# A change to a kernel

A Trainium2 kernel in raw Bass. Each change is traced through the code before it is run; then its result is given, and at the end why.

## The inputs

From the reference program:

~~~python
kernel_name = 'mk_xattn_seq_d1_seqx_r4_64a91f'
~~~

The reference program's inputs, by name, type and shape:

~~~text
x: float32 [16, 112, 320]
ctx_2048: float32 [16, 375, 512]
fside_S_0: float32 [112]
L0_xattn_W_q: float32 [320, 320]
L0_xattn_W_k: float32 [512, 320]
L0_xattn_W_v: float32 [512, 320]
L0_xattn_W_k_ip: float32 [512, 320]
L0_xattn_W_v_ip: float32 [512, 320]
L0_xattn_W_out: float32 [320, 320]
L0_xattn_b_out: float32 [320]
~~~

## The kernel

This version passes the check below. Parts that the changes do not touch are left out, as marked.

~~~python
import concourse.bass as bass
from concourse import mybir
from concourse.alu_op_type import AluOpType as ALU
from contextlib import ExitStack
F32 = mybir.dt.float32
F16 = mybir.dt.float16
ACT = mybir.ActivationFunctionType
AX = mybir.AxisListType
B, S, C = 16, 112, 320
T, E = 375, 512
NIP = 4
TX = T - NIP
H = 20
DH = C // H
P = 128
# ... lines 16 to 22 stand in the diff
HH = H // 2
VW = DH + 1 + NIP
OW = HH * 2 * VW
EPS = 1e-12
SEM_SCALE = 0.5
W_UP = 64.0
G_DOWN = 1.0 / 64.0
Q_SCALE = DH ** -0.5
NM = 10
PIECE_Q, PIECES_K, PIECES_V, PIECES_G = 0, (1, 2, 3), (5, 7, 9), (4, 6, 8)
# ... lines 33 to 37 left out
MAKE_STEP = {0: (0, 0, 2), **{2 * k - 1 + half: (k, half, half + 1) for k in range(1, NM) for half in range(2)}}
TAKE_STEP = {2 * k + 1: k for k in range(NM)}
NX = EC + 1
PIECES_TEXT, PIECE_X = tuple(range(EC)), EC
SPLIT_STEP = {2: 0, 4: 1, 6: 2, 8: 3, 10: 4}
POOL_PIECES = (2, 3, PIECE_X)
DVE_PIECES = tuple(k for k in range(NX) if k not in POOL_PIECES)
# ... lines 45 to 52 stand in the diff
SOFT = len(SOFT_AT)
# ... lines 54 to 61 stand in the diff
    return START_ORDER.index(k) if a.n == 0 else k
def channels(j):
    return P if j < CC - 1 else CR
class Batch:
    def __init__(self, n, odd, pair):
        self.n, self.odd, self.pair = n, odd, pair
    def next(self):
        return Batch(self.n + 1, 1 - self.odd, self.pair + self.odd)
    def last(self):
        return Batch(self.n - 1, 1 - self.odd, self.pair - (1 - self.odd))
def build(nc, x, x_t, ctx_t, ip, ip_t, mask, w_q, w_k, w_v, w_k_ip, w_v_ip, w_out, b_out, out):
    scratch = nc.dram_tensor("v_ip_scratch", (B * NIP, C), F32, kind="Internal").ap()
    stack = ExitStack()
    with stack:
        def sb(name, shape, dt=F32):
            return stack.enter_context(nc.sbuf_tensor(name, shape, dt))
        def ps(name, shape):
            return stack.enter_context(nc.psum_tensor(name, shape, F32))
        def sem(name):
            return stack.enter_context(nc.semaphore(name))
        ident = sb("ident", [P, P])
        ident_16 = sb("ident_16", [P, P], F16)
# ... lines 84 to 117 left out
        k_hi = sb("k_hi", [P, CC, T], F16)
        k_lo = sb("k_lo", [P, CC, T], F16)
        q_hi = sb("q_hi", [P, CC, 2, S_PAD], F16)
        q_lo = sb("q_lo", [P, CC, 2, S_PAD], F16)
        k_st = [sb(f"k_st{i}", [P, NG, T], F16) for i in range(2)]
        q_st = [sb(f"q_st{i}", [P, NG, 2, S_PAD], F16) for i in range(2)]
        gram_hi = [sb(f"gram_hi{i}", [TC, NT, TX], F16) for i in range(2)]
        gram_lo = [sb(f"gram_lo{i}", [TC, NT, TX], F16) for i in range(2)]
        gram_2hi = sb("gram_2hi", [TC, 2, TX], F16)
# ... lines 127 to 135 stand in the diff
        half_sb = [sb(f"half_sb{i}", [S, 2, OW]) for i in range(2)]
        ip_score = [sb(f"ip_score{i}", [S, H, NIP]) for i in range(2)]
        vals = sb("vals", [S, H, VW])
        rsum = sb("rsum", [S, H])
# ... lines 140 to 151 left out
        ps_pT = ps("ps_pT", [P, 512])
        ps_gram = [ps(f"ps_gram{i}", [P, 512]) for i in range(2)]
        ps_val = ps("ps_val", [P, 512])
        ps_prep = [ps(f"ps_prep{i}", [P, 512]) for i in range(2)]
        s_w = [sem(f"s_w{i}") for i in range(4)]
        s_wq, s_wo, s_ip = sem("s_wq"), sem("s_wo"), sem("s_ip")
        s_small = sem("s_small")
        s_ctx, s_x = sem("s_ctx"), [sem(f"s_x{i}") for i in range(2)]
        s_xt = [sem(f"s_xt{i}") for i in range(2)]
        s_ctx0 = [sem(f"s_ctx0_{e}") for e in range(EC)]
        s_vip_out, s_vip_in = sem("s_vip_out"), sem("s_vip_in")
        s_kst = [sem(f"s_kst{i}") for i in range(2)]
        s_qst = [sem(f"s_qst{i}") for i in range(2)]
        s_store = sem("s_store")
        s_zero, s_const, s_qmask, s_wsplit_hi, s_wsplit_lo = (sem(n) for n in ("s_zero", "s_const", "s_qmask", "s_wsplit_hi", "s_wsplit_lo"))
        s_wk_last = sem("s_wk_last")
        s_pool_set, s_fill, s_ipsq, s_ipdiag = sem("s_pool_set"), sem("s_fill"), sem("s_ipsq"), sem("s_ipdiag")
        s_setup_pe, s_setup_ev = sem("s_setup_pe"), sem("s_setup_ev")
        s_prep, s_prep_hi, s_prep_lo, s_part_lo = sem("s_prep"), sem("s_prep_hi"), sem("s_prep_lo"), sem("s_part_lo")
        s_split_hi, s_split_lo, s_split_pool = sem("s_split_hi"), sem("s_split_lo"), sem("s_split_pool")
# ... lines 172 to 179 stand in the diff
        s_fin_exp, s_attn_hi = sem("s_fin_exp"), sem("s_attn_hi")
        s_text_out, s_fin, s_fin_ev = sem("s_text_out"), sem("s_fin"), sem("s_fin_ev")
        SETUP_BANKS = (ps_prep[0], ps_gram[0], ps_gram[1])
        block = stack.enter_context(nc.Block())
        def reached(eng, s, value):
            if not (isinstance(value, int) and value <= 0):
                eng.wait_ge(s, value)
# ... lines 187 to 190 left out
        def load_rows(eng, dst, src, s):
            eng.dma_start(dst[:, 0:CC - 1, 0:C], src[0:(CC - 1) * P, :].rearrange("(c p) n -> p c n", p=P)).then_inc(s, 16)
            eng.dma_start(dst[0:CR, CC - 1, 0:C], src[(CC - 1) * P:C, :]).then_inc(s, 16)
# ... lines 194 to 198 left out
        def q_restack(odd, terms):
            return restack(q_st[odd], (q_hi, q_hi, q_lo, q_lo), terms)
        def k_restack(odd, terms):
            return restack(k_st[odd], (k_hi, k_lo, k_hi, k_lo), terms)
        @block.sync
        def _(sp):
            def load_ctx(a):
                sp.wait_ge(s_split_hi, NX * (a.n - 1) + PIECES_TEXT[-1] + 1)
                sp.wait_ge(s_split_lo, len(DVE_PIECES) * a.n)
                sp.wait_ge(s_split_pool, len(POOL_PIECES) * a.n - 1)
                sp.dma_start(ctx_sb[:, :, :], ctx_t[a.n, :, :].rearrange("(c p) t -> p c t", p=P)).then_inc(s_ctx, 16)
            def load_xt(a):
                reached(sp, s_split_hi, NX * (a.n - 1))
                reached(sp, s_split_pool, len(POOL_PIECES) * (a.n - 1))
                sp.dma_start(xt_sb[a.odd][:, 0:CC - 1, :], x_t[a.n, 0:(CC - 1) * P, :].rearrange("(c p) s -> p c s", p=P)).then_inc(s_xt[a.odd], 16)
                sp.dma_start(xt_sb[a.odd][0:CR, CC - 1, :], x_t[a.n, (CC - 1) * P:C, :]).then_inc(s_xt[a.odd], 16)
# ... lines 215 to 237 stand in the diff
                sp.dma_start(ctx_sb[:, e, :], ctx_t[0, e * P:(e + 1) * P, :]).then_inc(s_ctx0[e], 16)
            sp.wait_ge(s_zero, 1)
            load_xt(Batch(0, 0, 0))
            sp.dma_start(ip_rows[:, :], ip[:, :]).then_inc(s_ip, 16)
            sp.dma_start(ip_T[:, :, :], ip_t.rearrange("(c p) n -> p c n", p=P)).then_inc(s_ip, 16)
            load_context_weight(sp, 2)
            load_context_weight(sp, 1)
            load_xt(Batch(1, 1, 0))
            load_ctx(Batch(1, 1, 0))
            load_context_weight(sp, 3)
            sp.dma_start(bias_sb[:, :], b_out.partition_broadcast(S)).then_inc(s_small, 16)
            sp.dma_start(mask_sb[:, :], mask.rearrange("(s a) -> s a", a=1)).then_inc(s_small, 16)
            sp.wait_ge(s_const, 3)
            stack_q(Batch(0, 0, 0), (0, 1))
# ... lines 252 to 267 stand in the diff
            for x_ in xt_sb:
                nc.gpsimd.memset(x_[:, CC - 1, :], 0.0)
            nc.gpsimd.memset(wq_sb[:, 0:CC - 1, C:CC * P], 0.0)
# ... lines 271 to 273 left out
            nc.gpsimd.memset(ident[:, :], 0.0)
# ... lines 275 to 283 left out
            for t_ in (*text_hi, *text_lo):
                nc.gpsimd.memset(t_[:, :, T:T_PAD], 0.0)
            for t_ in (q_hi, q_lo, pT_hi, pT_lo):
                nc.gpsimd.memset(t_[:, :, :, S:S_PAD], 0.0)
            for t_ in (kip_hi, kip_lo):
                nc.gpsimd.memset(t_[:, CC - 1, :, :], 0.0)
            nc.gpsimd.memset(ident_16[:, :], 0.0).then_inc(s_fill, 1)
            pool.wait_ge(s_fill, 3)
            nc.gpsimd.affine_select(out=ident_16[:, :], in_=ident_16[:, :], compare_op=ALU.not_equal, fill=1.0,
                                    base=0, pattern=[[-1, P]], channel_multiplier=1).then_inc(s_const, 1)
# ... lines 294 to 300 stand in the diff
            nc.gpsimd.memset(vip_diag[:, :, :], 0.0).then_inc(s_pool_set, 1)
            def residual(a):
                pool.wait_ge(s_x[a.odd], 16 * (a.pair + 1))
                reached(pool, s_fin_ev, NF * (a.n - 1))
                nc.gpsimd.tensor_tensor(x_bias[a.odd][:, :], x_sb[a.odd][:, :], bias_sb[:, :], ALU.add).then_inc(s_xbias, 1)
            def batch_k_ip(a):
                reached(pool, s_kst[1 - a.odd], 256 * (a.last().pair + 1))
                for k_, ip in ((k_hi, kip_hi), (k_lo, kip_lo)):
                    last = nc.gpsimd.tensor_copy(k_[:, :, TX:T], ip[:, :, :, bass.ds(a.n, 1)].rearrange("p c n a -> p c (n a)"))
                last.then_inc(s_kip, 1)
# ... lines 311 to 313 left out
            pool.wait_ge(s_pool_set, 1)
            nc.gpsimd.tensor_tensor(ip_norm[:, 2:3], ip_norm[:, 1:2], minus_half[0:B * NIP, 0:1], ALU.pow).then_inc(s_pool_set, 1)
            pool.wait_ge(s_small, 32)
            def split_lo(a, k):
                pool.wait_ge(s_split_hi, NX * a.n + k + 1)
                if k in PIECES_TEXT:
                    hi, lo = (t[a.odd][:, k, 0:T] for t in (text_hi, text_lo))
                    last = nc.gpsimd.tensor_tensor(lo, ctx_sb[:, k, :], hi, ALU.subtract)
# ... lines 322 to 332 stand in the diff
                return nc.gpsimd.tensor_tensor(vals[:, half * HH:(half + 1) * HH, :], o[:, :, 0:VW], o[:, :, VW:2 * VW], ALU.add)
            def inverse_roots(part):
# ... lines 335 to 371 stand in the diff
                        residual(b)
                    if turning and SPLIT_STEP.get(h - 4) in POOL_PIECES:
# ... lines 374 to 380 stand in the diff
            def split3(dst, parts_l, parts_r, chunks, part=None):
                n, total = 0, 3 * chunks
                for c in range(chunks):
                    for a, b_ in ((0, 0), (0, 1), (1, 0)):
                        if part is None or c in part:
                            last = nc.tensor.matmul(dst, parts_l(a, c), parts_r(b_, c), start=(n == 0), stop=(n == total - 1))
# ... lines 387 to 389 left out
            def make(a, k, banks=ps_prep, half0=0, half1=2, at=0):
                bank = banks[place(a, k) % len(banks)]
                text = (text_hi[a.odd], text_lo[a.odd])
                part = range(half0 * EC // 2, half1 * EC // 2)
# ... lines 394 to 400 left out
                if k == PIECE_TURN_G and half0 == 0:
                    pe.wait_ge(s_prep_hi, NM * a.n + place(a, PIECES_G[1]) + 1)
# ... lines 403 to 420 left out
                elif k in PIECES_G:
                    i = PIECES_G.index(k)
                    m, n0 = TROWS[i], i * TC
                    hi, lo = text
# ... lines 425 to 445 left out
            def scores(b, h):
# ... lines 447 to 450 left out
                reached(pe, s_prob, g - 1)
                reached(pe, s_ip_score, g - 1)
                nc.tensor.matmul(ps_score[h % 2][:, 0:T], q_st[b.odd][:, h // 2, h % 2, :], k_st[b.odd][:, h // 2, :],
# ... lines 454 to 499 stand in the diff
                reached(pe, s_fin_ev, NF * f.n + k)
                if k == 0:
                    pe.wait_ge(s_soft, SOFT * (f.n + 1))
                    last = nc.tensor.transpose(bank[0:H * NIP, 0:S], fprob[:, :, :].rearrange("s h n -> s (h n)"), ident[0:S, 0:S])
                elif k == 1:
                    pe.wait_ge(s_vip_in, 16 * H)
                    last = nc.tensor.matmul(bank[0:S, 0:C], fprob_T[:, :], vip_diag[:, f.n, :] if isinstance(f.n, int)
# ... lines 507 to 547 left out
            pe.wait_ge(s_prep_lo, NM)
            pe.wait_ge(s_setup_ev, 4)
            def body(b, prepare, turning, finishing):
                finish_step = FINISH_STEP if prepare else LAST_FINISH_STEP
                for h in range(H):
# ... lines 553 to 558 left out
                    elif prepare:
                        transposes(b.next(), 0)
                    if finishing and h in finish_step:
                        finish(b.last(), finish_step[h], NM * (b.n + 1) + (h // 2 if prepare else 0))
                    products(b, h)
                    if prepare and h in MAKE_STEP:
# ... lines 565 to 570 stand in the diff
        @block.scalar
        def _(act):
            def split_hi(a, k, first=False):
                if k in PIECES_TEXT:
                    if first:
                        act.wait_ge(s_ctx0[k], 16)
                    elif k == 0:
# ... lines 578 to 586 left out
            def make_hi(a, k, banks=ps_prep):
                bank = banks[place(a, k) % len(banks)]
                act.wait_ge(s_prep, NM * a.n + place(a, k) + 1)
# ... lines 590 to 600 left out
                elif k in PIECES_G:
# ... lines 602 to 610 left out
                    last = nc.scalar.activation(val[a.odd][0:m, i, :, DH + 1:VW],
                                                bank[0:m, TX - n0:T - n0].unsqueeze(1).to_broadcast([m, H, NIP]), ACT.Copy, scale=G_DOWN)
                else:
                    i = PIECES_V.index(k)
                    m = TROWS[i]
                    last = nc.scalar.activation(val[a.odd][0:m, i, :, 0:DH], bank[0:m, 0:C].rearrange("p (h d) -> p h d", d=DH),
                                                ACT.Copy, scale=1.0 / W_UP)
                last.then_inc(s_prep_hi, 1)
            def exps(b, h):
# ... lines 620 to 640 stand in the diff
                    reached(act, s_text_out, b.n - 1)
                    reached(act, s_soft, SOFT * (b.n - 2) + SOFT_ARGS)
                nc.scalar.activation(half_sb[b.odd][:, half, :], ps_val[0:S, 0:OW], ACT.Copy).then_inc(s_half, 1)
            def fin_exp(f):
                act.wait_ge(s_soft, SOFT * f.n + SOFT_ARGS)
                reached(act, s_soft, SOFT * f.n)
                nc.scalar.activation(fexp[:, :, :], fused[:, :, :], ACT.Exp).then_inc(s_fin_exp, 1)
            def attn_out(f):
                act.wait_ge(s_fin, NF * f.n + 3)
                nc.scalar.activation(attn_hi[:, :, :].rearrange("p c s -> p (c s)"), ps_prep[1][:, 0:CC * S], ACT.Copy).then_inc(s_attn_hi, 1)
# ... lines 651 to 657 left out
            def split_weight(hi, raw, s, loads):
                act.wait_ge(s, 16 * loads)
                nc.scalar.activation(hi, raw, ACT.Copy, scale=W_UP).then_inc(s_wsplit_hi, 1)
# ... lines 661 to 665 left out
            nc.scalar.activation(wk_last[:, :, 0, :], w_raw[:, :, 0, C - CR:C], ACT.Copy, scale=W_UP).then_inc(s_wk_last, 1)
# ... lines 667 to 672 left out
            act.wait_ge(s_prep_hi, place(start, PIECES_K[-1]) + 1)
            act.wait_ge(s_kip, 1)
            for dst, src in k_restack(0, (0, 2)):
                act.dma_start(dst, src).then_inc(s_kst[0], 16)
            make_hi(start, PIECES_V[0], SETUP_BANKS)
            for k in range(NX):
                split_hi(Batch(1, 1, 0), k)
# ... lines 680 to 696 stand in the diff
                        split_hi(b.next().next(), SPLIT_STEP[h])
                    if finishing and (FINISH_STEP if prepare else LAST_FINISH_STEP).get(h) == 2:
                        attn_out(b.last())
                    if h + 3 < H:
# ... lines 701 to 717 stand in the diff
                act.wait_ge(s_store, 16 * B)
            all_batches(body, tail)
        @block.vector
        def _(dve):
            def low_part(out_, psum, scale, hi):
                return nc.vector.scalar_tensor_tensor(out=out_, in0=psum, scalar=scale, in1=hi, op0=ALU.mult, op1=ALU.subtract)
            def add_part(io, psum, scale):
                return nc.vector.scalar_tensor_tensor(out=io, in0=psum, scalar=scale, in1=io, op0=ALU.mult, op1=ALU.add)
            def split_lo(a, k):
                dve.wait_ge(s_split_hi, NX * a.n + k + 1)
                if k in PIECES_TEXT:
                    hi, lo = (t[a.odd][:, k, 0:T] for t in (text_hi, text_lo))
# ... lines 730 to 733 left out
            def make_lo(a, k, banks=ps_prep):
                bank = banks[place(a, k) % len(banks)]
                dve.wait_ge(s_prep_hi, NM * a.n + place(a, k) + 1)
# ... lines 737 to 751 left out
                elif k in PIECES_G:
# ... lines 753 to 756 left out
                    g, gl, v = gram_hi[a.odd], gram_lo[a.odd], val[a.odd]
                    low_part(gl[0:m, i, n0:n0 + m], bank[0:m, 0:m], G_DOWN, g[0:m, i, n0:n0 + m]).then_inc(s_part_lo, 1)
# ... lines 759 to 767 left out
                else:
                    i = PIECES_V.index(k)
                    m = TROWS[i]
                    last = low_part(val[a.odd][0:m, i, :, VW:VW + DH], bank[0:m, 0:C].rearrange("p (h d) -> p h d", d=DH),
                                    1.0 / W_UP, val[a.odd][0:m, i, :, 0:DH])
                last.then_inc(s_prep_lo, 1)
            def minimum(b, h):
                g = H * b.n + h
# ... lines 776 to 786 stand in the diff
                dve.wait_ge(s_dual, g + 1)
                nc.vector.tensor_tensor_reduce(out=quad_junk[:, h % 2, :], in0=ps_gram[h % 2][0:S, 0:TX], in1=dual[:, h % 2, :], scale=1.0,
                                               scalar=0.0, op0=ALU.mult, op1=ALU.add,
                                               accum_out=quad[b.odd][:, h:h + 1]).then_inc(s_quad, 1)
            def norms(f, k, h0, h1):
                r, n = rsum[:, h0:h1], nrm[:, :, h0:h1]
                if k == 0:
                    return nc.vector.reciprocal(r, vals[:, h0:h1, DH])
                if k == 1:
# ... lines 796 to 809 stand in the diff
                if k:
                    reached(dve, s_soft, SOFT * f.n + k)
                if k < SOFT_NORMS:
                    if k == 0:
# ... lines 814 to 822 stand in the diff
                    last = pair(fused[:, :, :], vals[:, :, DH + 1:VW], over_ip(nrm[:, 0, :]), ALU.mult)
                elif k == 6:
                    inv = ip_inv[:, :, bass.ds(f.n, 1)].rearrange("s n b -> s b n").to_broadcast([S, H, NIP])
                    last = pair(fused[:, :, :], fused[:, :, :], inv, ALU.mult)
                elif k == 7:
                    dve.wait_ge(s_ip_score, H * (f.n + 1))
                    last = pair(fused[:, :, :], fused[:, :, :], ip_score[f.odd][:, :, :], ALU.subtract)
                elif k == 8:
                    last = reduce(fmax[:, 0, :], fused[:, :, :], AX.X, ALU.max)
                elif k == 9:
                    last = pair(fused[:, :, :], fused[:, :, :], over_ip(fmax[:, 0, :]), ALU.subtract)
                elif k == 10:
                    dve.wait_ge(s_fin_exp, f.n + 1)
                    last = reduce(fmax[:, 1, :], fexp[:, :, :], AX.X, ALU.add)
                elif k == 11:
                    last = v.reciprocal(fmax[:, 2, :], fmax[:, 1, :])
                else:
                    reached(dve, s_fin, NF * f.n)
                    last = v.scalar_tensor_tensor(out=fprob[:, :, :], in0=fexp[:, :, :], scalar=mask_sb[:, 0:1], in1=over_ip(fmax[:, 2, :]),
                                                  op0=ALU.mult, op1=ALU.mult)
                last.then_inc(s_soft, 1)
            def finish(f, k):
# ... lines 845 to 848 left out
                elif k == 1:
                    dve.wait_ge(s_text_out, f.n + 1)
                    last = nc.vector.tensor_tensor(attn[:, 0:C], bank[0:S, 0:C], text_out[:, :], ALU.add)
                elif k == 2:
                    dve.wait_ge(s_attn_hi, f.n + 1)
                    hi, lo = (t[:, :, :].rearrange("p c s -> p (c s)") for t in (attn_hi, attn_lo))
# ... lines 855 to 864 left out
            nc.vector.tensor_scalar(q_mask[:, :], q_mask[:, :], -Q_SCALE / W_UP, None, ALU.mult).then_inc(s_qmask, 1)
            for k in range(NX):
                split_lo(start, k)
            def split_weight(n, lo, raw, hi):
                dve.wait_ge(s_wsplit_hi, n + 1)
                low_part(lo, raw, W_UP, hi).then_inc(s_wsplit_lo, 1)
            def copy_q(pieces):
                for dst, src in pieces:
                    nc.vector.tensor_copy(dst, src).then_inc(s_qst[0], 16)
# ... lines 874 to 879 left out
            dve.wait_ge(s_prep_lo, place(start, PIECE_Q) + 1)
# ... lines 881 to 898 left out
            dve.wait_ge(s_prep_lo, place(start, PIECES_K[-1]) + 1)
            dve.wait_ge(s_kip, 1)
            for dst, src in k_restack(0, (3,)):
                nc.vector.tensor_copy(dst, src).then_inc(s_kst[0], 16)
            dve.wait_ge(s_ip, 32)
            nc.vector.tensor_tensor_reduce(out=ip_sq[:, :], in0=ip_rows[:, :], in1=ip_rows[:, :], scale=1.0, scalar=0.0,
                                           op0=ALU.mult, op1=ALU.add, accum_out=ip_norm[:, 0:1]).then_inc(s_chain, 1)
            dve.wait_ge(s_chain, 2)
            nc.vector.tensor_scalar(ip_norm[:, 1:2], ip_norm[:, 0:1], EPS * EPS, None, ALU.max).then_inc(s_ipsq, 1)
            make_lo(start, PIECES_V[0], SETUP_BANKS)
            dve.wait_ge(s_pool_set, 2)
            nc.vector.tensor_scalar(ip_norm[:, 3:4], ip_norm[:, 2:3], SEM_SCALE / G_DOWN, None, ALU.mult).then_inc(s_chain, 1)
            dve.wait_ge(s_chain, 3)
            nc.vector.tensor_scalar(ip_diag[:, :], ident[0:64, 0:64], ip_norm[:, 3:4], None, ALU.mult).then_inc(s_ipdiag, 1)
            for k in range(NX):
                split_lo(Batch(1, 1, 0), k)
            make_lo(start, PIECES_V[1], SETUP_BANKS)
            minimum(start, 0)
            minimum(start, 1)
            dve.wait_ge(s_setup_pe, 2)
            nc.vector.tensor_copy(ip_inv[:, :, :].rearrange("s n b -> s (n b)"), ps_prep[1][0:S, 0:64]).then_inc(s_setup_ev, 1)
# ... lines 920 to 926 stand in the diff
            def body(b, prepare, turning, finishing):
                later = 0 if prepare else SOFT_LATER
                finish_step = FINISH_STEP if prepare else LAST_FINISH_STEP
                def softly(h, place):
                    if finishing and (h - later, place) in SOFT_AT:
                        soft(b.last(), SOFT_AT[h - later, place])
                for h in range(H):
                    if h + 3 < H:
                        minimum(b, h + 3)
                    elif prepare:
# ... lines 937 to 945 stand in the diff
                        finish(b.last(), finish_step[h])
                    softly(h, 1)
                    quadratic(b, h)
# ... lines 949 to 959 stand in the diff
_INS = ['fside_S_0', 'L0_xattn_W_q', 'L0_xattn_W_k', 'L0_xattn_W_v', 'L0_xattn_W_k_ip', 'L0_xattn_W_v_ip',
        'L0_xattn_W_out', 'L0_xattn_b_out']
def kernel(**inputs):
# ... lines 963 to 979 left out
~~~

## The check

Each version is built for the chip and then run in the instruction-level simulator with its race detector on. The run must end, and the outputs must be finite and agree with the reference within bounds. A version can fail by a data race, a semaphore race, a deadlock, NaN or inf, wrong values, a read of memory that it has not written, or a refusal by the build. The simulator fills memory that was never written with NaN and refuses most reads of bytes that still belong to an earlier tile.

## Change 1, to the kernel above

~~~diff
--- before.py
+++ after.py
@@ -16,7 +16,7 @@
 EC = E // P
 CC = (C + P - 1) // P
 CR = C - (CC - 1) * P
-TC = T // 3
+TC = P
 NT = 3
 TROWS = [min(TC, TX - i * TC) for i in range(NT)]
 NG = C // 32
@@ -45,8 +45,11 @@
 NF = 4
 FINISH_STEP = {12: 0, 14: 1, 16: 2, 18: 3}
 LAST_FINISH_STEP = {13: 0, 15: 1, 17: 2, 19: 3}
-VALS_STEP, POW_STEPS, EXP_STEP = 0, (3, 4, 5, 6), 9
-SOFT_AT = {(2, 0): 0, (2, 1): 1, (2, 2): 2, (3, 0): 3,
+HI_SLOTS = LO_SLOTS = 4
+VAL_LATER = 2
+AHEAD_VALS_STEP, AHEAD_NORM_STEPS, AHEAD_POW_STEPS = 13, (14, 15, 16, 17), (18, 19)
+VALS_STEP, POW_STEPS, EXP_STEP = 2, (5, 6), 9
+SOFT_AT = {(3, 1): 0, (3, 2): 1, (4, 0): 2, (4, 1): 3,
            (7, 2): 4, (8, 0): 5, (8, 1): 6, (8, 2): 7, (9, 0): 8, (9, 1): 9,
            (10, 1): 10, (10, 2): 11, (11, 0): 12}
 SOFT_LATER = 1
@@ -54,8 +57,11 @@
 SOFT_NORMS, SOFT_ARGS = 4, 10
 TEXT_OUT_STEP = 8
 K_IP_STEP, RESIDUAL_STEP = 1, 11
-POW_HEADS = H // len(POW_STEPS)
-AHEAD_VALS_STEP, AHEAD_NORM_STEPS, AHEAD_POW_STEPS = 14, (15, 16, 17, 18), (18, 19)
+POWS = len(AHEAD_POW_STEPS) + len(POW_STEPS)
+POW_HEADS = H // POWS
+AHEAD = 1 + SOFT_NORMS
+Q_STACK_STEP, K_STACK_STEP, LOAD_X_STEP = 2, 8, 17
+VIP_AT = {(0, 1): 2, (0, 16): 3, (0, 17): 3, (0, 18): 3, (0, 19): 3, (1, 0): 1, (1, 1): 3, (1, 7): 1, (1, 9): 1}
 S_PAD = P
 T_PAD = NT * P
 def place(a, k):
@@ -127,9 +133,10 @@
         val = [sb(f"val{i}", [TC, NT, H, 2 * VW], F16) for i in range(2)]
         low = sb("low", [S, 4])
         prob = sb("prob", [S, 4, T])
-        pT_hi = sb("pT_hi", [TC, 2, NT, S_PAD], F16)
-        pT_lo = sb("pT_lo", [TC, 2, NT, S_PAD], F16)
-        prob_16 = sb("prob_16", [S, 2, TX], F16)
+        prob_hi = sb("prob_hi", [S, HI_SLOTS, T_PAD], F16)
+        prob_lo = sb("prob_lo", [S, LO_SLOTS, T_PAD], F16)
+        pT_hi = sb("pT_hi", [TC, HI_SLOTS, NT, S_PAD], F16)
+        pT_lo = sb("pT_lo", [TC, LO_SLOTS, NT, S_PAD], F16)
         dual = sb("dual", [S, 2, TX])
         quad_junk = sb("quad_junk", [S, 2, TX])
         quad = [sb(f"quad{i}", [S, H]) for i in range(2)]
@@ -172,8 +179,9 @@
         s_xbias, s_kip = sem("s_xbias"), sem("s_kip")
         s_score, s_low, s_prob = sem("s_score"), sem("s_low"), sem("s_prob")
         s_ip_score = sem("s_ip_score")
-        s_pT, s_pT_hi, s_pT_lo = sem("s_pT"), sem("s_pT_hi"), sem("s_pT_lo")
-        s_prob_16, s_dual = sem("s_prob_16"), sem("s_dual")
+        s_prob_hi, s_prob_lo, s_dual = sem("s_prob_hi"), sem("s_prob_lo"), sem("s_dual")
+        s_pT, s_pT_hi = sem("s_pT"), sem("s_pT_hi")
+        s_pT_lo = [sem(f"s_pT_lo{i}") for i in range(LO_SLOTS)]
         s_gram, s_val, s_quad, s_half = sem("s_gram"), sem("s_val"), sem("s_quad"), sem("s_half")
         s_ahead = sem("s_ahead")
         s_vals, s_chain, s_soft, s_rn = sem("s_vals"), sem("s_chain"), sem("s_soft"), sem("s_rn")
@@ -215,23 +223,32 @@
             def load_x(a):
                 reached(sp, s_xbias, a.n - 1)
                 sp.dma_start(x_sb[a.odd][:, :], x[a.n, :, :]).then_inc(s_x[a.odd], 16)
-            def stack_q(a, terms=range(4)):
-                reached(sp, s_score, H * (a.n - 1))
-                sp.wait_ge(s_prep_lo, NM * a.n + place(a, PIECE_Q) + 1)
-                for dst, src in q_restack(a.odd, terms):
+            def stack_q(a, terms=range(4), part=slice(0, 16)):
+                if part.start == 0:
+                    reached(sp, s_score, H * (a.n - 1))
+                    sp.wait_ge(s_prep_lo, NM * a.n + place(a, PIECE_Q) + 1)
+                for dst, src in q_restack(a.odd, terms)[part]:
                     sp.dma_start(dst, src).then_inc(s_qst[a.odd], 16)
-            def stack_k(a, terms=range(4)):
-                sp.wait_ge(s_prep_lo, NM * a.n + place(a, PIECES_K[-1]) + 1)
-                sp.wait_ge(s_kip, a.n + 1)
-                for dst, src in k_restack(a.odd, terms):
+            def stack_k(a, terms=range(4), part=slice(0, 16)):
+                if part.start == 0:
+                    sp.wait_ge(s_prep_lo, NM * a.n + place(a, PIECES_K[-1]) + 1)
+                    sp.wait_ge(s_kip, a.n + 1)
+                for dst, src in k_restack(a.odd, terms)[part]:
                     sp.dma_start(dst, src).then_inc(s_kst[a.odd], 16)
-            def spread_v_ip():
+            def turn_lo(b, h):
+                g = H * b.n + h
+                sp.wait_ge(s_prob_lo, g + 1)
+                reached(sp, s_val, g + 1 - LO_SLOTS)
+                sp.dma_start_transpose(pT_lo[:, h % LO_SLOTS, :, 0:S], prob_lo[:, h % LO_SLOTS, :]).then_inc(s_pT_lo[h % LO_SLOTS], 16)
+            def bring_v_ip():
                 sp.wait_ge(s_setup_ev, 4)
                 sp.dma_start(scratch[:, :], vip_rows[:, :]).then_inc(s_vip_out, 16)
-                sp.wait_ge(s_vip_out, 16)
-                sp.wait_ge(s_pool_set, 1)
+            def spread_v_ip(h0, h1):
+                if h0 == 0:
+                    sp.wait_ge(s_vip_out, 16)
+                    sp.wait_ge(s_pool_set, 1)
                 vip_view = scratch.rearrange("(n b) c -> n b c", n=NIP)
-                for h in range(H):
+                for h in range(h0, h1):
                     sp.dma_start(vip_diag[h * NIP:(h + 1) * NIP, :, h * DH:(h + 1) * DH],
                                  vip_view[:, :, h * DH:(h + 1) * DH]).then_inc(s_vip_in, 16)
             for e in range(EC):
@@ -252,16 +269,28 @@
             stack_k(Batch(0, 0, 0), (1,))
             load_rows(sp, wo_sb, w_out, s_wo)
             load_x(Batch(0, 0, 0))
+            for h in range(2):
+                turn_lo(Batch(0, 0, 0), h)
             def body(b, prepare, turning, finishing):
-                if turning:
-                    load_ctx(b.next().next())
-                    load_xt(b.next().next())
-                if isinstance(b.n, int) and b.n == 0:
-                    spread_v_ip()
-                if prepare:
-                    stack_q(b.next())
-                    stack_k(b.next())
-                    load_x(b.next())
+                for h in range(H):
+                    if h + 2 < H:
+                        turn_lo(b, h + 2)
+                    elif prepare:
+                        turn_lo(b.next(), h + 2 - H)
+                    if turning and h == 0:
+                        load_ctx(b.next().next())
+                        load_xt(b.next().next())
+                    if (b.n, h) == (0, 0):
+                        bring_v_ip()
+                    if (b.n, h) in VIP_AT:
+                        done = sum(VIP_AT[at] for at in VIP_AT if at < (b.n, h))
+                        spread_v_ip(done, done + VIP_AT[b.n, h])
+                    if prepare and 0 <= h - Q_STACK_STEP < 8:
+                        stack_q(b.next(), part=slice(2 * (h - Q_STACK_STEP), 2 * (h - Q_STACK_STEP) + 2))
+                    if prepare and 0 <= h - K_STACK_STEP < 8:
+                        stack_k(b.next(), part=slice(2 * (h - K_STACK_STEP), 2 * (h - K_STACK_STEP) + 2))
+                    if prepare and h == LOAD_X_STEP:
+                        load_x(b.next())
             all_batches(body, lambda b: None)
         @block.gpsimd
         def _(pool):
@@ -294,7 +323,8 @@
             nc.gpsimd.memset(minus_half[:, :], -0.5)
             nc.gpsimd.memset(ones[:, :], 1.0)
             nc.gpsimd.memset(attn[:, C:CC * P], 0.0)
-            nc.gpsimd.memset(prob[:, :, TX:T], 0.0)
+            nc.gpsimd.memset(prob_hi[:, :, TX:T_PAD], 0.0)
+            nc.gpsimd.memset(prob_lo[:, :, TX:T_PAD], 0.0)
             for v in val:
                 nc.gpsimd.memset(v[:, :, :, DH:DH + 1], 1.0)
                 nc.gpsimd.memset(v[:, :, :, VW + DH:VW + DH + 1], 0.0)
@@ -322,11 +352,12 @@
                 else:
                     last = nc.gpsimd.tensor_tensor(x_lo[:, :, :], xt_sb[a.odd][:, :, :], x_hi[:, :, :], ALU.subtract)
                 last.then_inc(s_split_pool, 1)
-            def duals(b, h):
-                g = H * b.n + h
-                pool.wait_ge(s_prob_16, g + 1)
-                reached(pool, s_quad, g - 1)
-                nc.gpsimd.tensor_tensor(dual[:, h % 2, :], prob[:, h % 4, 0:TX], prob_16[:, h % 2, :], ALU.subtract).then_inc(s_dual, 1)
+            def probs_lo(b, h):
+                g = H * b.n + h
+                pool.wait_ge(s_prob_hi, g + 1)
+                reached(pool, s_pT_lo[h % LO_SLOTS], 16 * (g // LO_SLOTS))
+                nc.gpsimd.tensor_tensor(prob_lo[:, h % LO_SLOTS, 0:TX], prob[:, h % 4, 0:TX], prob_hi[:, h % HI_SLOTS, 0:TX],
+                                        ALU.subtract).then_inc(s_prob_lo, 1)
             def sum_values(f, half):
                 pool.wait_ge(s_half, 2 * f.n + half + 1)
                 o = half_sb[f.odd][:, half, :].rearrange("s (h w) -> s h w", w=2 * VW)
@@ -335,37 +366,36 @@
                 h0 = part * POW_HEADS
                 nc.gpsimd.tensor_tensor(nrm[:, 3, h0:h0 + POW_HEADS], nrm[:, 2, h0:h0 + POW_HEADS],
                                         minus_half[0:S, 0:POW_HEADS], ALU.pow).then_inc(s_rn, 1)
-            def end(f, step, ahead=False):
-                if step == VALS_STEP:
+            def end_ahead(f, step):
+                if step == AHEAD_VALS_STEP:
                     reached(pool, s_text_out, f.n)
                     reached(pool, s_soft, SOFT * (f.n - 1) + SOFT_ARGS)
-                    if not ahead:
-                        sum_values(f, 0)
+                    sum_values(f, 0).then_inc(s_ahead, 1)
+                if step in AHEAD_POW_STEPS:
+                    pool.wait_ge(s_ahead, AHEAD * (f.n + 1))
+                    inverse_roots(AHEAD_POW_STEPS.index(step))
+            def end(f, step):
+                if step == VALS_STEP:
                     sum_values(f, 1).then_inc(s_vals, 1)
-                if step in POW_STEPS and not (ahead and POW_STEPS.index(step) * POW_HEADS < HH):
+                if step in POW_STEPS:
                     pool.wait_ge(s_soft, SOFT * f.n + SOFT_NORMS)
-                    inverse_roots(POW_STEPS.index(step))
+                    inverse_roots(len(AHEAD_POW_STEPS) + POW_STEPS.index(step))
                 if step == TEXT_OUT_STEP:
                     pool.wait_ge(s_vals, f.n + 1)
                     reached(pool, s_fin_ev, NF * f.n)
                     nc.gpsimd.tensor_tensor(text_out[:, :].rearrange("s (h d) -> s h d", d=DH), vals[:, :, 0:DH],
                                             rsum[:, :].unsqueeze(2).to_broadcast([S, H, DH]), ALU.mult).then_inc(s_text_out, 1)
-            duals(Batch(0, 0, 0), 0)
+            for h in range(2):
+                probs_lo(Batch(0, 0, 0), h)
             def body(b, prepare, turning, finishing):
                 for h in range(H):
-                    if h + 1 < H:
-                        duals(b, h + 1)
+                    if h + 2 < H:
+                        probs_lo(b, h + 2)
                     elif prepare:
-                        duals(b.next(), 0)
+                        probs_lo(b.next(), h + 2 - H)
                     if finishing:
                         end(b.last(), h)
-                    if not prepare and h == AHEAD_VALS_STEP:
-                        pool.wait_ge(s_text_out, b.n)
-                        pool.wait_ge(s_soft, SOFT * (b.n - 1) + SOFT_ARGS)
-                        sum_values(b, 0).then_inc(s_ahead, 1)
-                    if not prepare and h in AHEAD_POW_STEPS:
-                        pool.wait_ge(s_ahead, 1 + SOFT_NORMS)
-                        inverse_roots(AHEAD_POW_STEPS.index(h))
+                    end_ahead(b, h)
                     if prepare and h == K_IP_STEP:
                         batch_k_ip(b.next())
                     if h == RESIDUAL_STEP:
@@ -374,7 +404,7 @@
                         split_lo(b.next().next(), SPLIT_STEP[h - 4])
             def tail(b):
                 for step in range(TEXT_OUT_STEP + 1):
-                    end(b.last(), step, ahead=True)
+                    end(b.last(), step)
             all_batches(body, tail)
         @block.tensor
         def _(pe):
@@ -454,46 +484,60 @@
                                  start=True, stop=True).then_inc(s_score, 1)
             def transposes(b, h):
                 g = H * b.n + h
-                pe.wait_ge(s_prob, g + 1)
-                reached(pe, s_pT_lo, g)
+                turned = ps_pT[:, :].bitcast(F16)[:, 0:NT * S]
+                pe.wait_ge(s_prob_hi, g + 1)
+                reached(pe, s_pT_hi, g)
                 for i in range(NT):
-                    last = nc.tensor.transpose(ps_pT[0:TC, i * S:(i + 1) * S], prob[:, h % 4, i * TC:(i + 1) * TC],
-                                               ident[0:S, 0:S])
+                    last = nc.tensor.transpose(turned[:, i * S:(i + 1) * S], prob_hi[:, h % HI_SLOTS, i * TC:(i + 1) * TC],
+                                               ident_16[0:S, 0:S])
                 last.then_inc(s_pT, 1)
+            def gram_part(b, h, i):
+                hi, gh, gl = pT_hi[0:TROWS[i], h % HI_SLOTS, i, :], gram_hi[b.odd], gram_lo[b.odd]
+                nc.tensor.matmul(ps_gram[h % 2][:, 0:TX], hi, gh[0:TROWS[i], i, :], start=(i == 0), stop=False, skip_group_check=True)
+                last = nc.tensor.matmul(ps_gram[h % 2][:, i * TC:TX], hi, gl[0:TROWS[i], i, i * TC:TX], start=False,
+                                        stop=(i == NT - 1), skip_group_check=True)
+                if i == NT - 1:
+                    last.then_inc(s_gram, 1)
+            def val_part(b, h, i):
+                r, o, v = TROWS[i], h % HH * 2 * VW, val[b.odd]
+                nc.tensor.matmul(ps_val[:, o:o + 2 * VW], pT_hi[0:r, h % HI_SLOTS, i, :], v[0:r, i, h, :], start=(i == 0), stop=False,
+                                 skip_group_check=True)
+                last = nc.tensor.matmul(ps_val[:, o:o + VW], pT_lo[0:r, h % LO_SLOTS, i, :], v[0:r, i, h, 0:VW], start=False,
+                                        stop=(i == NT - 1), skip_group_check=True)
+                if i == NT - 1:
+                    last.then_inc(s_val, 1)
+            def values_ready(b, h):
+                g = H * b.n + h
+                pe.wait_ge(s_pT_lo[h % LO_SLOTS], 16 * (g // LO_SLOTS + 1))
+                if h % HH == 0:
+                    reached(pe, s_half, 2 * b.n + h // HH)
             def products(b, h):
                 g = H * b.n + h
                 if h == 0:
                     pe.wait_ge(s_prep_lo, NM * (b.n + 1))
-                pe.wait_ge(s_pT_lo, g + 1)
+                pe.wait_ge(s_pT_hi, g + 1)
                 reached(pe, s_quad, g - 1)
-                gh, gl, v = gram_hi[b.odd], gram_lo[b.odd], val[b.odd]
-                hh = h % HH
-                o = hh * 2 * VW
-                def gram_part(i):
-                    hi = pT_hi[0:TROWS[i], h % 2, i, :]
-                    nc.tensor.matmul(ps_gram[h % 2][:, 0:TX], hi, gh[0:TROWS[i], i, :], start=(i == 0), stop=False, skip_group_check=True)
-                    last = nc.tensor.matmul(ps_gram[h % 2][:, i * TC:TX], hi, gl[0:TROWS[i], i, i * TC:TX], start=False,
-                                            stop=(i == NT - 1), skip_group_check=True)
-                    if i == NT - 1:
-                        last.then_inc(s_gram, 1)
-                def val_part(i):
-                    r = TROWS[i]
-                    nc.tensor.matmul(ps_val[:, o:o + 2 * VW], pT_hi[0:r, h % 2, i, :], v[0:r, i, h, :], start=(i == 0), stop=False,
-                                     skip_group_check=True)
-                    last = nc.tensor.matmul(ps_val[:, o:o + VW], pT_lo[0:r, h % 2, i, :], v[0:r, i, h, 0:VW], start=False,
-                                            stop=(i == NT - 1), skip_group_check=True)
-                    if i == NT - 1:
-                        last.then_inc(s_val, 1)
-                if hh == 0:
+                late = (b, h - VAL_LATER) if h >= VAL_LATER else (b.last(), h - VAL_LATER + H)
+                if g < VAL_LATER:
                     for i in range(NT):
-                        gram_part(i)
-                    reached(pe, s_half, 2 * b.n + h // HH)
+                        gram_part(b, h, i)
+                elif late[1] % HH == 0:
                     for i in range(NT):
-                        val_part(i)
+                        gram_part(b, h, i)
+                    values_ready(*late)
+                    for i in range(NT):
+                        val_part(*late, i)
                 else:
+                    gram_part(b, h, 0)
+                    values_ready(*late)
                     for i in range(NT):
-                        gram_part(i)
-                        val_part(i)
+                        val_part(*late, i)
+                        if i + 1 < NT:
+                            gram_part(b, h, i + 1)
+            def late_values(b, h):
+                values_ready(b, h)
+                for i in range(NT):
+                    val_part(b, h, i)
             def finish(f, k, made):
                 bank = ps_prep[(k + 1) % 2]
                 pe.wait_ge(s_prep_lo, made)
@@ -565,6 +609,8 @@
                         k, half0, half1 = MAKE_STEP[h]
                         make(b.next(), k, half0=half0, half1=half1, at=h)
             def tail(b):
+                for h in range(H - VAL_LATER, H):
+                    late_values(b.last(), h)
                 for k in range(NF):
                     finish(b.last(), k, NM * B)
             all_batches(body, tail)
@@ -620,21 +666,25 @@
                 g = H * b.n + h
                 act.wait_ge(s_low, g + 1)
                 reached(act, s_dual, g - 3)
+                reached(act, s_prob_lo, g - 3)
                 nc.scalar.activation(prob[:, h % 4, 0:TX], ps_score[h % 2][0:S, 0:TX], ACT.Exp, bias=low[:, h % 4:h % 4 + 1],
                                      scale=-1.0).then_inc(s_prob, 1)
                 if h == 0:
                     reached(act, s_soft, SOFT * (b.n - 2) + SOFT_ARGS)
                 nc.scalar.activation(ip_score[b.odd][:, h, :], ps_score[h % 2][0:S, TX:T], ACT.Copy).then_inc(s_ip_score, 1)
+            def turned_out(b, h):
+                g = H * b.n + h
+                act.wait_ge(s_pT, g + 1)
+                reached(act, s_val, g + 1 - HI_SLOTS)
+                turned = ps_pT[:, :].bitcast(F16)[:, 0:NT * S]
+                nc.scalar.activation(pT_hi[:, h % HI_SLOTS, :, 0:S], turned.rearrange("p (c s) -> p c s", s=S), ACT.Copy).then_inc(s_pT_hi, 1)
             def probs_hi(b, h):
                 g = H * b.n + h
-                act.wait_ge(s_pT, g + 1)
-                reached(act, s_val, g - 1)
-                nc.scalar.activation(pT_hi[:, h % 2, :, 0:S], ps_pT[0:TC, 0:NT * S].rearrange("p (c s) -> p c s", s=S), ACT.Copy).then_inc(s_pT_hi, 1)
-            def halve(b, h):
-                g = H * b.n + h
                 act.wait_ge(s_prob, g + 1)
-                reached(act, s_dual, g - 1)
-                nc.scalar.activation(prob_16[:, h % 2, :], prob[:, h % 4, 0:TX], ACT.Copy, scale=0.5).then_inc(s_prob_16, 1)
+                reached(act, s_pT, g + 1 - HI_SLOTS)
+                reached(act, s_prob_lo, g + 1 - HI_SLOTS)
+                reached(act, s_dual, g + 1 - HI_SLOTS)
+                nc.scalar.activation(prob_hi[:, h % HI_SLOTS, 0:TX], prob[:, h % 4, 0:TX], ACT.Copy).then_inc(s_prob_hi, 1)
             def half_out(b, half):
                 act.wait_ge(s_val, H * b.n + (half + 1) * HH)
                 if half == 0:
@@ -680,17 +730,18 @@
             make_hi(start, PIECES_V[1], SETUP_BANKS)
             exps(start, 0)
             exps(start, 1)
+            probs_hi(start, 0)
             make_hi(start, PIECES_V[2], SETUP_BANKS)
-            probs_hi(start, 0)
-            halve(start, 0)
+            probs_hi(start, 1)
+            turned_out(start, 0)
             exps(start, 2)
             split_weight(wo_hi[:, :, :], wo_sb[:, :, :], s_wo, 2)
             def body(b, prepare, turning, finishing):
                 for h in range(H):
                     if h + 1 < H:
-                        probs_hi(b, h + 1)
+                        turned_out(b, h + 1)
                     elif prepare:
-                        probs_hi(b.next(), 0)
+                        turned_out(b.next(), 0)
                     if prepare and h in TAKE_STEP:
                         make_hi(b.next(), TAKE_STEP[h])
                     if turning and h in SPLIT_STEP:
@@ -701,17 +752,20 @@
                         exps(b, h + 3)
                     elif prepare:
                         exps(b.next(), h + 3 - H)
-                    if h % HH == HH - 1:
-                        half_out(b, h // HH)
-                    if h + 1 < H:
-                        halve(b, h + 1)
+                    if h + 2 < H:
+                        probs_hi(b, h + 2)
                     elif prepare:
-                        halve(b.next(), 0)
+                        probs_hi(b.next(), h + 2 - H)
+                    if h == HH - 1 + VAL_LATER:
+                        half_out(b, 0)
+                    if finishing and h == VAL_LATER - 1:
+                        half_out(b.last(), 1)
                     if finishing and h == EXP_STEP + (0 if prepare else SOFT_LATER):
                         fin_exp(b.last())
                     if finishing and h == H - 1:
                         store(b.last())
             def tail(b):
+                half_out(b.last(), 1)
                 fin_exp(b.last())
                 attn_out(b.last())
                 store(b.last())
@@ -776,11 +830,11 @@
                 dve.wait_ge(s_score, g + 1)
                 reached(dve, s_prob, g - 3)
                 nc.vector.tensor_reduce(low[:, h % 4:h % 4 + 1], ps_score[h % 2][0:S, 0:TX], AX.X, ALU.min).then_inc(s_low, 1)
-            def probs_lo(b, h):
-                g = H * b.n + h
-                dve.wait_ge(s_pT_hi, g + 1)
-                nc.vector.tensor_tensor(pT_lo[:, h % 2, :, 0:S], ps_pT[0:TC, 0:NT * S].rearrange("p (c s) -> p c s", s=S),
-                                        pT_hi[:, h % 2, :, 0:S], ALU.subtract).then_inc(s_pT_lo, 1)
+            def duals(b, h):
+                g = H * b.n + h
+                dve.wait_ge(s_prob_hi, g + 1)
+                nc.vector.scalar_tensor_tensor(out=dual[:, h % 2, :], in0=prob[:, h % 4, 0:TX], scalar=2.0, in1=prob_hi[:, h % HI_SLOTS, 0:TX],
+                                               op0=ALU.mult, op1=ALU.subtract).then_inc(s_dual, 1)
             def quadratic(b, h):
                 g = H * b.n + h
                 dve.wait_ge(s_gram, g + 1)
@@ -796,14 +850,14 @@
                     return nc.vector.tensor_tensor(n[:, 0, :], quad[f.odd][:, h0:h1], r, ALU.mult)
                 if k == 2:
                     return nc.vector.tensor_tensor(n[:, 1, :], n[:, 0, :], r, ALU.mult)
-                return nc.vector.tensor_scalar(n[:, 2, :], n[:, 1, :], 2.0 / G_DOWN, EPS * EPS, ALU.mult, ALU.max)
+                return nc.vector.tensor_scalar(n[:, 2, :], n[:, 1, :], 1.0 / G_DOWN, EPS * EPS, ALU.mult, ALU.max)
             def norms_ahead(f, k):
-                dve.wait_ge(s_ahead, k + 1)
+                dve.wait_ge(s_ahead, AHEAD * f.n + k + 1)
                 if k == 0:
                     dve.wait_ge(s_quad, H * f.n + HH)
                     dve.wait_ge(s_text_out, f.n)
                 norms(f, k, 0, HH).then_inc(s_ahead, 1)
-            def soft(f, k, ahead=False):
+            def soft(f, k):
                 def over_ip(v):
                     return v.unsqueeze(2).to_broadcast([S, H, NIP])
                 v, reduce, pair = nc.vector, nc.vector.tensor_reduce, nc.vector.tensor_tensor
@@ -814,9 +868,9 @@
                         dve.wait_ge(s_vals, f.n + 1)
                         dve.wait_ge(s_quad, H * (f.n + 1))
                         reached(dve, s_text_out, f.n)
-                    last = norms(f, k, HH if ahead else 0, H)
+                    last = norms(f, k, HH, H)
                 elif k == 4:
-                    dve.wait_ge(s_rn, len(POW_STEPS) * (f.n + 1))
+                    dve.wait_ge(s_rn, POWS * (f.n + 1))
                     reached(dve, s_fin_exp, f.n)
                     last = pair(nrm[:, 0, :], nrm[:, 3, :], rsum[:, :], ALU.mult)
                 elif k == 5:
@@ -920,7 +974,7 @@
             dve.wait_ge(s_setup_pe, 3)
             nc.vector.tensor_copy(vip_rows[:, :], ps_val[0:64, 0:C]).then_inc(s_setup_ev, 1)
             make_lo(start, PIECES_V[2], SETUP_BANKS)
-            probs_lo(start, 0)
+            duals(start, 0)
             minimum(start, 2)
             split_weight(3, wo_lo[:, :, :], wo_sb[:, :, :], wo_hi[:, :, :])
             dve.wait_ge(s_small, 32)
@@ -937,9 +991,9 @@
                         minimum(b.next(), h + 3 - H)
                     softly(h, 0)
                     if h + 1 < H:
-                        probs_lo(b, h + 1)
+                        duals(b, h + 1)
                     elif prepare:
-                        probs_lo(b.next(), 0)
+                        duals(b.next(), 0)
                     if prepare and h in TAKE_STEP:
                         make_lo(b.next(), TAKE_STEP[h])
                     if finishing and h in finish_step:
@@ -949,11 +1003,11 @@
                     softly(h, 2)
                     if turning and SPLIT_STEP.get(h) in DVE_PIECES:
                         split_lo(b.next().next(), SPLIT_STEP[h])
-                    if not prepare and h in AHEAD_NORM_STEPS:
+                    if h in AHEAD_NORM_STEPS:
                         norms_ahead(b, AHEAD_NORM_STEPS.index(h))
             def tail(b):
                 for k in range(SOFT):
-                    soft(b.last(), k, ahead=True)
+                    soft(b.last(), k)
                 for k in range(NF):
                     finish(b.last(), k)
             all_batches(body, tail)
~~~

### Trace

1. Hunks in order.
 - `TC = P`: TROWS becomes 128, 128, 115.
 - Constants: four slots, `VAL_LATER = 2`, new soft/pow/ahead steps, `POWS = 4`, `AHEAD = 5`, `VIP_AT`.
 - Buffers: `prob_hi`, `prob_lo` added; `pT_hi`, `pT_lo` grow to four slots; `prob_16` goes.
 - Semaphores: `s_prob_hi`, `s_prob_lo`, four `s_pT_lo`.
 - SP: `turn_lo` (DMA transpose), stacking in pairs, `spread_v_ip` in parts, a loop over heads.
 - Pool: pad memsets, `probs_lo`, `end_ahead`, `end`.
 - PE: f16 transposes into a bitcast `ps_pT`, values two heads late, tail.
 - ACT: `turned_out`, `probs_hi`, `half_out` moved.
 - DVE: `duals`, norm factor 1.0, `norms_ahead` every batch, `soft` on the upper half.

2. Shapes. Three blocks of 128 cover T_PAD = 384. `val` and the grams get 128 partitions. TROWS was already uneven (125, 125, 121), so visible users of `m` keep working. The hidden lines of `make` cannot be checked. Net SBUF growth per partition is 3072 + 3072 + 3072 - 1484 = 7732 B; the total cannot be formed.

3. PE transposes. `turned[:, i * S:(i + 1) * S]` is [128, 112] F16 at bytes 0, 224, 448: unit step, even runs, 4-byte starts. The Trainium skill's PSUM page says a 2-byte transpose writes pairs as words and lands right in exactly that case; output dtype equals input dtype. Columns 371..383 of `prob_hi` are read: `memset(prob_hi[:, :, TX:T_PAD], 0.0)` stands where the old pad memset of `prob` stood, ahead of the `s_pool_set` chain that reaches DVE and, through `s_ipdiag`, the PE setup. Written before use, as far as the printed setup shows.

4. DMA transpose. `prob_lo[:, slot, :]` is [112, 384], 2-byte, 112 a multiple of 16, destination SBUF; block c, row p matches column c*128+p. Slot stride is 768 B, a multiple of 32. Issued from SP only, so is there a second transposing stream? The printed ACT DMAs are plain. The skill's corruption case needs two streams; it does not arise.

5. Slot reuse of `prob_lo` and `pT_lo`. Head g=4, slot 0: Pool waits `s_pT_lo[0]` >= 16, the transpose of g=0. SP then waits `s_prob_lo` >= 5 and `s_val` >= 1, so PE has finished reading slot 0. PE waits `s_pT_lo[0]` >= 32. For g=319 (slot 3): Pool 16*79, PE 16*80. One DMA per slot is in flight, and each later increment follows the earlier waits. Closed.

6. `prob_hi` slot. `probs_hi(g)` waits `s_pT`, `s_prob_lo`, `s_dual` >= g-3, so all three readers of g-4 are done. `prob` slot: `exps(g)` waits `s_dual` and `s_prob_lo` >= g-3; ACT's own read is implied by these. `pT_hi`: `turned_out(g)` waits `s_val` >= g-3, and gram g-4 precedes value g-4 on PE, whose matmuls complete in order. `ps_pT`: `transposes(g)` waits `s_pT_hi` >= g. Each reader has its guard.

7. `dual`. DVE now writes slot (h+1)%2 at step h, while `quadratic(h-1)` was its last reader, on the same engine; the old `reached(pool, s_quad, g - 1)` is gone. Can the write overtake the read? The skill calls DVE strict FIFO and starts the next op after the pipe empties, or earlier if it is not held; its warning concerns reads after writes, which here have `dve.wait_ge(s_dual, g + 1)`. A later in-order write after an earlier read does not hurt. A detector that wanted an explicit wait remains a small doubt.

8. Arithmetic. Old: p - hi/2 with factor 2; new: 2p - hi with factor 1. Equal. `duals` writes fp32, with both inputs starting at partition 0.

9. Late values. Step h multiplies values of h-2. g=0,1 skip; step 2 does head 0. Step 12 does head 10 and waits `s_half` >= 2n+1, from `half_out(b, 0)` at ACT step 11, which needs `s_val` 20n+10, head 9 at PE step 11. At batch n+1 steps 0 and 1, heads 18 and 19 run; ACT step 1 does `half_out(b.last(), 1)`; PE step 2 waits `s_half` >= 2(n+1). The tail gives 320 values. Is `val` of the old batch overwritten meanwhile? PIECES_G start at PE step 7, after products(b,1), and ACT waits `s_prep`. Safe.

10. Cycle check at a middle step g. PE: `transposes(g+1)` needs `s_prob_hi` g+2 and `s_pT_hi` g+1, both from ACT step g-1. ACT step g: `turned_out(g+1)` needs that transpose and `s_val` g-2, from PE step g-1. Pool step g needs `probs_hi(g+2)` from ACT step g and the DMA of g-2, issued at SP step g-4. SP step g waits `s_val` g-1, from PE step g. ACT step 11 waits on PE step 11, which needs only ACT step 10. Setup: `probs_hi(0)`, `probs_hi(1)` precede `turned_out(0)`; `exps(2)` needs `minimum(2)`, behind `duals(0)`, whose `s_prob_hi` 1 is already given. No cycle.

11. `s_ahead`. Per batch one Pool and four DVE increments; DVE waits 5n+k+1, Pool 5(n+1) at step 18, before the next batch's step 13. Is `dve.wait_ge(s_text_out, f.n)` a fault at f.n = 0? The language's own copy example waits for `i*32` at i=0; closed. `rsum` lower half is rewritten after text_out of n-1. Pool step 13 waits `SOFT * (f.n - 1) + SOFT_ARGS`, so soft 4 and 5 have read `nrm` and `vals`.

12. Softmax chain. `sum_values(f,1)` at step 2, soft 0..3 at (3,1)..(4,1), pows at 5, 6, soft 4 at (7,2) waiting `s_rn` 4(f+1). With `SOFT_LATER`, (5,1) still lets Pool step 5 go. Parts 0..3 cover five heads each.

13. SP. `VIP_AT` sums to 2+12+6 = 20, the last at (1,9), before finish 1 at PE step 14. Stacking: eight steps of two is 16 DMAs, 256 counts; query 2..9, key 8..15. `restack` and `all_batches` are left out: slicing and tuple tests need a list and integer batches. `load_ctx` at step 0 waits for splits of the previous body. Nothing printed breaks.

14. Forecast. No fault follows from the printed lines. The riskiest new access is the DMA transpose into `pT_lo`, closed by `reached(sp, s_val, g + 1 - LO_SLOTS)` and the per-slot `s_pT_lo`; the residue is builder acceptance of its operands and the in-order overwrite of `dual`.

Verdict before the run: it passes the check (chance of passing: 77 in 100).

### Result

The version failed with a data race.

~~~text
RaceCondition: Single-core race (core 0)
WRITE(dual) without proper synchronization with prior op READ(dual) which is DVE instruction #68, but this WRITE is only synchronized with DVE instructions through #66.
Prior Instruction I-18875 : DVE TENSOR_TENSOR_REDUCE wait:S[s_dual]>=1 out=[dt.float32@quad_junk_set:[[742, 112], [1, 371]], dt.float32@quad0_set:[[20, 112], [1, 1]]] in=[dt.float32@ps_gram0_set:[[512, 112], [1, 371]], dt.float32@dual_set:[[742, 112], [1, 371]], 0, 1] isa_opcode=174 verify=True op_name=TENSOR_TENSOR_REDUCE rd1_en=True subdim=0 shape=CustomDveShape.TTSS imm2=0.0 row=1 perf_max=0 stateful=False 
Current Instruction I-18880 : DVE TensorScalarPtr wait:S[s_prob_hi]>=3 out=[dt.float32@dual_set:[[742, 112], [1, 371]]] in=[dt.float32@prob_set+750:[[1500, 112], [1, 371]], 2, dt.float16@prob_hi_set+768:[[1536, 112], [1, 371]]] op0=AluOpType.mult reverse0=False op1=AluOpType.subtract reverse1=False apply_transpose=False is_tensor_scalar_addr=False is_scalar_tensor_tensor=True is_tensor_tensor_scan=False negate_second_output=False  update:S[s_dual]++1
~~~

## Trying a fix

Step 7 of the trace named this pair and wrongly closed it by queue order. In the message the current write waits for `s_prob_hi` >= 3, so it is `duals` of g = 2 and writes `dual` slot 0. The prior operation waits for `s_dual` >= 1, so it is `quadratic` of g = 0, which reads that slot. The read is DVE instruction #68; the write is ordered only after #66. Change 1 moved `duals` from Pool to DVE and dropped `reached(pool, s_quad, g - 1)`. A repair has to make `duals(g)` wait until `quadratic(g - 2)` has completed, which is a count of g - 1 on `s_quad`. `dual` has only these two users, so the wait belongs in `duals`. The other printed slots (`prob`, `prob_hi`, `prob_lo`, `pT_hi`, `pT_lo`) carry such waits.

~~~diff
--- before.py
+++ after.py
@@ -834,4 +834,5 @@
                 g = H * b.n + h
                 dve.wait_ge(s_prob_hi, g + 1)
+                reached(dve, s_quad, g - 1)
                 nc.vector.scalar_tensor_tensor(out=dual[:, h % 2, :], in0=prob[:, h % 4, 0:TX], scalar=2.0, in1=prob_hi[:, h % HI_SLOTS, 0:TX],
                                                op0=ALU.mult, op1=ALU.subtract).then_inc(s_dual, 1)
~~~

For g = 2 the wait asks for `s_quad` >= 1, the increment of the very read in the message, and the same holds for every later g and across batches. `quadratic(g - 2)` stands one DVE step before `duals(g)`, so the wait adds no cycle; g = 0 and 1 are skipped by `reached`. No space is added. The remaining risk is a second fault later in the run, such as in the DMA transposes or the left-out lines. Chance of passing: 82 in 100.

The patched version passed the check.

The run confirms that one wait in `duals` removes the reported race and that no other printed or left-out line fails the check; the patched version was not run on a chip. The patch cures the fault. It keeps every part of the change and gives up only the freedom of DVE to start writing a `dual` slot before the read of that slot two heads earlier has completed. No other place needs mending.

## Why change 1 failed

The deciding rule comes from the message: for the checker, queue order on DVE does not count as synchronization for a write after a read. The writer needs an explicit drain, or a wait, direct or through a chain of waits on other engines, on an increment made by the reader or by a later compute instruction on DVE.

Before the change the writer was on Pool and the reader on DVE, and `reached(pool, s_quad, g - 1)` ordered the two. The move made them neighbours in one queue, where the only wait left, on `s_prob_hi`, is counted by ACT and says nothing of the DVE read.

On a chip the case is unclear and not run. The Trainium skill calls DVE strict FIFO and describes a drain, yet says an instruction that is not held starts earlier; its measured same-engine failures are reads after writes.

The trace in hindsight. Step 7 went wrong. It found the removed wait, the right slot and the right last reader, then closed with "A later in-order write after an earlier read does not hurt." That took issue order on DVE for completion, on a skill page whose measured failures are the opposite hazard, and left the detector as "a small doubt".

The printed code showed the gap: `dve.wait_ge(s_dual, g + 1)` orders the later read after the write, never the next write after that read. The kernel also waits on DVE's own semaphores elsewhere, as in `dve.wait_ge(s_chain, 2)` and `reached(dve, s_soft, SOFT * f.n + k)`, which hints that same-engine order is not relied on.

Step 14 repeated the error by listing the overwrite of `dual` as residue beneath the DMA transpose. The counts rechecked in steps 2, 5, 9 and 10 hold.

To carry over. When work in raw Bass moves onto the engine that also reads its buffer, check that the wait guarding slot reuse moves with it. For this checker, program order on DVE does not order a new write after an earlier read.
